# A change to a kernel

A Trainium2 kernel in raw Bass. Each change is traced through the code before it is run; then its result is given, and at the end why.

## The inputs

From the reference program:

~~~python
kernel_name = 'mk_vit_tower_d1_tok_img512_r4_83a207'
~~~

The reference program's inputs, by name, type and shape:

~~~text
x: float32 [64, 3, 112, 112]
L0_tok_W_patch: float32 [768, 128]
L0_tok_b_patch: float32 [128]
L0_tok_pos_embed: float32 [1, 49, 128]
L0_tok_W_coord: float32 [128, 8]
L0_tok_b_coord: float32 [8]
L0_tok_W_spinor: float32 [128, 4]
L0_tok_b_spinor: float32 [4]
L0_tok_W_embed: float32 [8, 128]
L0_tok_b_embed: float32 [128]
L0_tok_ln_gamma: float32 [128]
L0_tok_ln_beta: float32 [128]
L0_tok_W_out: float32 [128, 128]
L0_tok_b_out: float32 [128]
L0_attn_Lambda_re: float32 [128, 64]
L0_attn_Lambda_im: float32 [128, 64]
L0_attn_P: float32 [128, 64, 2]
L0_attn_B: float32 [128, 64, 2]
L0_attn_C: float32 [128, 64, 2]
L0_attn_D: float32 [128]
L0_attn_log_step: float32 [128]
L0_ffn_gate_w: float32 [8, 128]
L0_ffn_gate_b: float32 [8]
L0_ffn_sw1: float32 [2, 512, 128]
L0_ffn_sb1: float32 [2, 512]
L0_ffn_sw2: float32 [2, 128, 512]
L0_ffn_sb2: float32 [2, 128]
L0_ffn_rw1: float32 [8, 512, 128]
L0_ffn_rb1: float32 [8, 512]
L0_ffn_rw2: float32 [8, 128, 512]
L0_ffn_rb2: float32 [8, 128]
~~~

## The kernel

This version passes the check below. Parts that the changes do not touch are left out, as marked.

~~~python
from contextlib import ExitStack
import concourse.bass as bass
from concourse import mybir
F32 = mybir.dt.float32
F32R = mybir.dt.float32r
ALU = mybir.AluOpType
ACT = mybir.ActivationFunctionType
AX = mybir.AxisListType
B, C, IMG, P = 64, 3, 112, 16
NH = IMG // P
L = NH * NH
D = 128
DC, DS = 8, 4
N = 64
F = 512
FO = F // 128
NS, E = 2, 8
NX = NS + E
T = B * L
PAIR = 2 * L
NPAIR = B // 2
GP = 4
GT = GP * PAIR
NG = T // GT
TILES = 4
TI = B // TILES
TR = TI * NH
HR = TR // 2
KT = C * 2
HP = D // 2
CH = HP // TILES
CONV_H = 16
W_CONV = 2 * NX - D // CONV_H
W_OUT = 3
LN_EPS = 1e-5
KIND = 8
V_BPATCH, V_GAMMA, V_BETA, V_RB2 = 0, 1, 2, 3
V_SB2 = V_RB2 + E
V_B1 = V_SB2 + NS
NV = V_B1 + NX * FO
def tower(nc, x, W_patch, b_patch, pos_embed, W_coord, b_coord, W_spinor, b_spinor, W_embed, b_embed,
# ... lines 42 to 44 left out
    with ctx:
        base = (nc.sbuf_base + 31) // 32 * 32
        end = {}
        def place(name, shape, region, dt=F32):
            size = 4
            for n in shape[1:]:
                size *= n
            at = end[region]
            end[region] = (at + size + 31) // 32 * 32
            return nc.alloc_sbuf_tensor_at(name, shape, dt, offset=at)
        def region(name, start, size):
            end[name] = start
            return start + size
        def sem(name):
            return ctx.enter_context(nc.semaphore(name))
        at = base
        SA, SB_, SC, SH = 4 * F * NX * 4, PAIR * D * 4, 2 * NX * F * 4, NPAIR * D * 4
# ... lines 62 to 64 left out
        at = region("h", at, SH)
# ... lines 66 to 74 left out
        vrows = place("vrows", [NV, D], "su")
        prow = place("prow", [L, D], "su")
        wcrow = place("wcrow", [D, DC], "su")
        wcT = place("wcT", [DC, D], "su")
        we = place("we", [DC, D], "su")
        bccol = place("bccol", [DC, 1], "su")
        gwrow = place("gwrow", [E, D], "su")
# ... lines 82 to 86 left out
        lsraw = place("lsraw", [HP, 2], "su")
# ... lines 88 to 90 left out
        Wp = place("Wp", [128, KT, D], "a")
        wout = place("wout", [D, D], "a")
        wce = place("wce", [D, D], "a")
# ... lines 94 to 113 left out
        VR = place("VR", [128, HP, 2 * KIND], "b1")
        VQ = place("VQ", [128, HP, 2 * KIND], "b1")
# ... lines 116 to 119 left out
        RT = place("RT", [128, CH, L], "b1")
        QT = place("QT", [128, CH, L], "b1")
# ... lines 122 to 124 left out
        par = place("par", [128, 8, HP], "b1")
# ... lines 126 to 138 left out
        ident = place("ident", [128, 128], "k")
        wsp = place("wsp", [D, DS], "k")
        brow = place("brow", [1, 2, D], "su")
        bsp = place("bsp", [PAIR, DS], "k")
        gbb = place("gbb", [PAIR, E], "k")
        gwT = place("gwT", [D, E], "k")
        vcol = place("vcol", [D, NV], "k")
        posb = place("posb", [D, L], "k")
        sb2s = place("sb2s", [D, 1], "k")
        tan2 = place("tan2", [128, L], "k")
        tcol = place("tcol", [L, 1], "k")
        dft = place("dft", [L, 2 * L], "k")
# ... lines 151 to 159 left out
        sp = place("sp", [PAIR, 2 * GP, DS], "k")
        k0 = place("k0", [PAIR, 2 * GP], "k")
        none = place("none", [PAIR, GP], "k")
        ones = place("ones", [1, PAIR], "k", F32R)
        bhi = place("bhi", [1, 2, D], "k", F32R)
        blo = place("blo", [1, 2, D], "k", F32R)
        ksb = place("ksb", [L, D], "k")
        rev = place("rev", [PAIR, E], "k")
        assert end["k"] <= nc.sbuf_usable_end, (end["k"], nc.sbuf_usable_end)
        kpad = nc.dram_tensor("kpad", [2 * L, D], F32).ap()
        cwd = nc.dram_tensor("cwd", [NG, GP, E, PAIR], F32).ap()
        bank = [ctx.enter_context(nc.psum_tensor(f"bank{i}", [128, 512], F32)) for i in range(8)]
        ld_par, ld_tok, ld_vec = sem("ld_par"), sem("ld_tok"), sem("ld_vec")
        ld_x = [sem(f"ld_x{c}") for c in range(C)]
        ld_raw, ld_toep, ld_skip = sem("ld_raw"), sem("ld_toep"), sem("ld_skip")
        ld_cw = [sem(f"ld_cw{e}") for e in range(E)]
        st_zero, st_k, st_cw, st_out = sem("st_zero"), sem("st_k"), sem("st_cw"), sem("st_out")
        lsrep_ready, par_T, ls_T, vec_T = sem("lsrep_ready"), sem("par_T"), sem("ls_T"), sem("vec_T")
        wcT_ready, wce_T, tok_const, s2_ready = sem("wcT_ready"), sem("wce_T"), sem("tok_const"), sem("s2_ready")
        zero_ready, v_zeroed, pool_const = sem("zero_ready"), sem("v_zeroed"), sem("pool_const")
        bias_ready = sem("bias_ready")
        b_ready, sq_ready, rec_ready, r_ready, q_ready = (sem(n) for n in ("b_ready", "sq_ready", "rec_ready", "r_ready", "q_ready"))
        cauchy_done, kk_ready, at_ready, k_T, k_ready = (sem(n) for n in ("cauchy_done", "kk_ready", "at_ready", "k_T", "k_ready"))
        tp_done = [sem(f"tp_done{i}") for i in range(2)]
        tp_copied = [sem(f"tp_copied{i}") for i in range(2)]
# ... lines 185 to 189 left out
            [sem(f"{n}{i}") for i in range(2)] for n in
            ("xnT_done", "xnT_ready", "wout_done", "h_ready", "u_ready"))
        stats_ready, rstd_ready = ([sem(f"{n}{i}") for i in range(2)] for n in ("stats_ready", "rstd_ready"))
        w_T, w_hi, w_lo = sem("w_T"), sem("w_hi"), sem("w_lo")
        conv_done, conv_copied, conv_T, conv_read = sem("conv_done"), sem("conv_copied"), sem("conv_T"), sem("conv_read")
        stats2, rstd2, y_ready, y_T, yh_ready, yl_ready = (sem(n) for n in ("stats2", "rstd2", "y_ready", "y_T", "yh_ready", "yl_ready"))
        gate_done, lg_ready, exp_ready, cw_ready, cw_T, cwT_ready = (sem(n) for n in ("gate_done", "lg_ready", "exp_ready", "cw_ready", "cw_T", "cwT_ready"))
        up_done, act_done, split_done, down_done = sem("up_done"), sem("act_done"), sem("split_done"), sem("down_done")
        scaled, added, out_T, out_ready = sem("scaled"), sem("added"), sem("out_T"), sem("out_ready")
        block = ctx.enter_context(nc.Block())
        def weights(i, w1, w2):
            return w1[:, i, :] if i < NX else w2[:, i - NX, :, :].rearrange("p o d -> p (o d)")
        def pairs(k, half):
            return bass.ds(2 * GP * k + GP * half, GP)
        @block.sync
        def _(sp_):
            def load_x(k, c):
                src = x[bass.ds(TI * k, TI), c].rearrange("b (p i) w -> b p (i w)", p=NH)
                sp_.dma_start(Xc[c][:, :], src).then_inc(ld_x[c], 16)
            for c in range(C):
                load_x(0, c)
            sp_.wait_ge(zero_ready, 1)
            sp_.dma_start(kpad[L:2 * L, :], zeros[:, :]).then_inc(st_zero, 16)
            sp_.dma_start(skip[L - 1:L, :], D_.unsqueeze(0)).then_inc(ld_skip, 16)
            with sp_.Fori(1, TILES) as k:
                for c in range(C):
                    sp_.wait_ge(x_sorted[c], k)
                    load_x(k, c)
            sp_.wait_ge(bias_ready, 1)
            sp_.wait_ge(st_zero, 16)
            for dst, src in ((raw1[:, 0:NS * FO, :], sw1), (raw1[:, NS * FO:NX * FO, :], rw1)):
                sp_.dma_start(dst, src.rearrange("e (o p) d -> p (e o) d", p=128)).then_inc(ld_raw, 16)
            for dst, src in ((raw2[:, 0:NS, :], sw2), (raw2[:, NS:NX, :], rw2)):
                sp_.dma_start(dst, src.rearrange("e d f -> d e f")).then_inc(ld_raw, 16)
            sp_.wait_ge(st_zero, 16)
            def zero_block(b):
                dst = Tt[(1 - b) * L:(2 - b) * L, b * L:(b + 1) * L, :].rearrange("m l h -> m (l h)")
                sp_.dma_start(dst, kpad[L:2 * L, :].rearrange("l h -> (l h)").unsqueeze(0).broadcast_to([L, L * D])).then_inc(ld_toep, 16)
            zero_block(1)
            sp_.wait_ge(cauchy_done, TILES)
            zero_block(0)
            sp_.wait_ge(k_ready, 1)
            sp_.dma_start(kpad[0:L, :], ksb[:, :]).then_inc(st_k, 16)
            sp_.wait_ge(st_k, 16)
            for b in range(2):
                src = bass.AP(kpad.tensor, (L - 1) * D, [[D, L], [-D, L], [1, D]])
                sp_.dma_start(Tt[b * L:(b + 1) * L, b * L:(b + 1) * L, :], src).then_inc(ld_toep, 16)
            def routing(c, first):
                sp_.wait_ge(cwT_ready, c + 1)
                sp_.dma_start(cwd[bass.ds(c, 1)].rearrange("c g e t -> (c g e) t"), cwT[:, :]).then_inc(st_cw, 16)
                sp_.wait_ge(st_cw, 16 * (c + 1))
                for e in range(E):
                    if not first:
                        sp_.wait_ge(scaled, 9 * (c - 1) + e + 2)
                    src = cwd[bass.ds(c, 1), :, e, :].broadcast_to([128, GP, PAIR])
                    sp_.dma_start(cwb[:, e, :].rearrange("p (g t) -> p g t", g=GP), src).then_inc(ld_cw[e], 16)
            def store(c):
                sp_.wait_ge(out_ready, c + 1)
                dst = out.rearrange("b l d -> (b l) d")[bass.ds(GT * c, GT), :].rearrange("(p i) d -> i p d", p=GP)
                sp_.dma_start(dst, osb[:, :, :]).then_inc(st_out, 16)
            routing(0, True)
            with sp_.Fori(1, NG) as c:
                routing(c, False)
                store(c - 1)
            store(NG - 1)
            sp_.wait_ge(st_out, 16 * NG)
        @block.gpsimd
        def _(pool):
            nc.gpsimd.memset(skip[:, :], 0.0)
            nc.gpsimd.memset(zeros[:, :], 0.0).then_inc(zero_ready, 1)
            nc.gpsimd.memset(VR[:, :, :], 0.0)
            nc.gpsimd.memset(VQ[:, :, :], 0.0).then_inc(v_zeroed, 1)
            for e in range(E):
                nc.gpsimd.memset(rev[:, e:e + 1], float(E - e))
            nc.gpsimd.memset(none[:, :], 0.0)
            nc.gpsimd.memset(eps[:, :], LN_EPS)
            nc.gpsimd.memset(mhalf[:, :], -0.5).then_inc(pool_const, 1)
            pool.wait_ge(pool_const, 1)
            def inv_std(i, n):
                nc.gpsimd.tensor_tensor(rstd[i][:, 0:n], mv[i][:, 0:n, 1], eps[:, 0:n], ALU.add)
                pool.drain()
                return nc.gpsimd.tensor_tensor(rstd[i][:, 0:n], rstd[i][:, 0:n], mhalf[:, 0:n], ALU.pow)
            for k in range(TILES + 1):
                if k < TILES:
                    pool.wait_ge(rec_ready, k + 1)
                    pool.wait_ge(cauchy_done, k)
                    nc.gpsimd.tensor_tensor(QT[:, :, :], dT[:, :, :], bT[:, :, :], ALU.mult).then_inc(q_ready, 1)
                if k >= 1:
                    pool.wait_ge(stats_ready[1], k)
                    inv_std(1, 2 * GP).then_inc(rstd_ready[1], 1)
                if k < TILES:
                    pool.wait_ge(stats_ready[0], k + 1)
                    inv_std(0, 2 * GP).then_inc(rstd_ready[0], 1)
            def second_norm(c, first):
                pool.wait_ge(stats2, c + 1)
                if not first:
                    pool.wait_ge(y_ready, c)
                inv_std(0, GP)
                pool.drain()
                nc.gpsimd.tensor_tensor(shift[:, :], mv[0][:, 0:GP, 0], rstd[0][:, 0:GP], ALU.mult)
                pool.drain()
                nc.gpsimd.tensor_tensor(shift[:, :], none[:, :], shift[:, :], ALU.subtract).then_inc(rstd2, 1)
            def add_experts(c):
                for e in range(E):
                    pool.wait_ge(scaled, 9 * c + e + 2)
                    nc.gpsimd.tensor_tensor(acc[:, :], acc[:, :], tmp[e % 2][:, :], ALU.add).then_inc(added, 1)
                    pool.drain()
            second_norm(0, True)
            with pool.Fori(0, NG - 1) as c:
                second_norm(c + 1, False)
                add_experts(c)
            add_experts(NG - 1)
        @block.scalar
        def _(act):
            def load(dst, src, s):
                act.dma_start(dst, src).then_inc(s, 16)
            load(ident[:, :], c_ident, ld_par)
            load(lsraw[:, :], log_step.rearrange("(a b) -> a b", b=2), ld_par)
            for dst, src in ((praw, P_), (braw, B_), (craw, C_)):
                load(dst[:, :, :], src.rearrange("(a b) n t -> a (b n) t", b=2), ld_par)
            for dst, src in ((lre, Lambda_re), (lim, Lambda_im)):
                load(dst[:, :], src.rearrange("(a b) n -> a (b n)", b=2), ld_par)
            load(tan2[:, :], c_tan[0:1, :].broadcast_to([128, L]), ld_par)
            load(tcol[:, :], c_tan[1, :].unsqueeze(1), ld_par)
            load(dft[:, :], c_dft, ld_par)
            def rows(v):
                return v.unsqueeze(0)
            for at, src in ((V_BPATCH, rows(b_patch)), (V_GAMMA, rows(ln_gamma)), (V_BETA, rows(ln_beta)), (V_RB2, rb2),
                            (V_SB2, sb2), (V_B1, sb1.rearrange("e (o p) -> (e o) p", p=128)),
                            (V_B1 + NS * FO, rb1.rearrange("e (o p) -> (e o) p", p=128))):
                load(vrows[at:at + src.shape[0], :], src, ld_vec)
            load(prow[:, :], pos_embed[0], ld_vec)
            load(wcrow[:, :], W_coord, ld_vec)
            load(gwrow[:, :], gate_w, ld_vec)
            load(we[:, :], W_embed, ld_vec)
            load(bccol[:, :], b_coord.unsqueeze(1), ld_vec)
            load(Wp[:, :, :], W_patch.rearrange("(t p) d -> p t d", p=128), ld_tok)
            load(wsp[:, :], W_spinor, ld_tok)
            load(wout[:, :], W_out, ld_tok)
            load(brow[:, 0, :], rows(b_embed), ld_tok)
            load(brow[:, 1, :], rows(b_out), ld_tok)
            load(bsp[:, :], rows(b_spinor).broadcast_to([PAIR, DS]), ld_tok)
            load(gbb[:, :], rows(gate_b).broadcast_to([PAIR, E]), ld_tok)
            def copy_patches(k, t):
                for i, (lo, hi) in enumerate(((0, 4), (4, NH))):
                    act.wait_ge(tp_done[i], KT * k + t + 1)
                    nc.scalar.copy(patchT[:, t, lo:hi, :].rearrange("p w r -> p (w r)"),
                                   bank[i][:, 0:(hi - lo) * TR]).then_inc(tp_copied[i], 1)
            def sort_pixels(k, c):
                act.wait_ge(ld_x[c], 16 * (k + 1))
                nc.scalar.copy(Xr[c][:, :, :, :].rearrange("r w i j -> r i w j"),
                               Xc[c][:, :].rearrange("r (i w j) -> r i w j", i=P, w=NH)).then_inc(x_sorted[c], 1)
            def back(k):
                for half in range(2):
                    act.wait_ge(xnT_done[half], k + 1)
                    nc.scalar.activation(xnT[half][:, :], bank[7 - half][:, 0:GT], ACT.Identity, scale=vcol[:, V_GAMMA:V_GAMMA + 1],
                                         bias=vcol[:, V_BETA:V_BETA + 1]).then_inc(xnT_ready[half], 1)
            def back_out(k):
                for half in range(2):
                    act.wait_ge(wout_done[half], k + 1)
                    nc.scalar.copy(h[:, pairs(k, half), :].rearrange("p g d -> p (g d)"), bank[4 + half][0:PAIR, :]).then_inc(h_ready[half], 1)
            def tile(k, first, more):
                for t in range(KT):
                    copy_patches(k, t)
                    if t == 1:
                        act.wait_ge(b_ready, k + 1)
                        nc.scalar.activation(dT[:, :, :], bT[:, :, :], ACT.Square).then_inc(sq_ready, 1)
                    if t == 3 and not first:
                        back(k - 1)
                    if t == 5 and not first:
                        back_out(k - 1)
                    if t % 2 == 1 and more:
                        sort_pixels(k + 1, t // 2)
                for half in range(2):
                    act.wait_ge(a_done[half], k + 1)
                    nc.scalar.copy(xtok[half][:, :, :].rearrange("p g d -> p (g d)"), bank[6 - 4 * half][0:PAIR, :]).then_inc(xtok_ready[half], 1)
                act.wait_ge(cauchy_done, k + 1)
                nc.scalar.copy(kk[:, bass.ds(2 * CH * k, 2 * CH), :].rearrange("p c v -> p (c v)"),
                               bank[3][0:L, 0:2 * CH * KIND]).then_inc(kk_ready, 1)
            for c in range(C):
                sort_pixels(0, c)
            act.wait_ge(ls_T, 1)
            nc.scalar.activation(s2[:, :], bank[4][:, 0:HP], ACT.Exp, scale=-1.0).then_inc(s2_ready, 1)
            tile(0, True, True)
            with act.Fori(1, TILES - 1) as k:
                tile(k, False, True)
            tile(TILES - 1, False, False)
            def high_weights(lo, hi):
                for i in range(lo, hi):
                    act.wait_ge(w_T, i + 1)
                    nc.scalar.copy(weights(i, w1h, w2h), bank[i % 3][:, :]).then_inc(w_hi, 1)
            high_weights(0, W_OUT)
            act.wait_ge(k_T, 1)
            nc.scalar.copy(ksb[:, :], bank[3][0:L, 384:512]).then_inc(k_ready, 1)
            back(TILES - 1)
            back_out(TILES - 1)
            high_weights(W_OUT, NX)
            act.wait_ge(u_ready[0], TILES)
            act.wait_ge(u_ready[1], TILES)
            high_weights(NX, W_CONV)
            for i in range(D // CONV_H):
                act.wait_ge(conv_done, i + 1)
                if i >= 2:
                    act.wait_ge(conv_T, i - 1)
                nc.scalar.copy(cv[i % 2][:, :], bank[3 + 4 * (i % 2)][:, 0:4 * PAIR]).then_inc(conv_copied, 1)
                high_weights(W_CONV + i, W_CONV + i + 1)
            def norm(c, first):
                act.wait_ge(rstd2, c + 1)
                for g in range(GP):
                    last = nc.scalar.activation(yt[:, g, :], h[:, GP * c + g, :], ACT.Identity,
                                                scale=rstd[0][:, g:g + 1], bias=shift[:, g:g + 1])
                last.then_inc(y_ready, 1)
            def high_y(c, first):
                act.wait_ge(y_T, c + 1)
                if not first:
                    act.wait_ge(gate_done, c)
                    act.wait_ge(yl_ready, c)
                nc.scalar.copy(y32[:, :], bank[7][:, 0:GT])
                nc.scalar.copy(yh[:, bass.ds(GT * c, GT)], bank[7][:, 0:GT]).then_inc(yh_ready, 1)
            def exps(c):
                act.wait_ge(lg_ready, c + 1)
                nc.scalar.activation(pr[:, :, :], lg[:, :, :], ACT.Exp).then_inc(exp_ready, 1)
            def chunk(c, first, last):
                for e in range(NX):
# ... lines 414 to 419 left out
                    for o in range(FO):
                        act.wait_ge(up_done, FO * NX * c + FO * e + o + 1)
                        if o == 0 and not (first and e < 2):
                            act.wait_ge(split_done, 2 * (NX * c + e - 1))
                        b1 = vcol[:, V_B1 + FO * e + o:V_B1 + FO * e + o + 1]
                        gelu = nc.scalar.activation(gf[e % 2][:, o, :], bank[o][:, 0:GT], ACT.Gelu, bias=b1)
                        if o == FO - 1:
                            gelu = nc.scalar.activation(gh[e % 2][:, o, :], bank[o][:, 0:GT], ACT.Gelu, bias=b1)
                        gelu.then_inc(act_done, 1)
            norm(0, True)
            high_y(0, True)
            exps(0)
            chunk(0, True, False)
            with act.Fori(1, NG - 1) as c:
                chunk(c, False, False)
            chunk(NG - 1, False, True)
        @block.vector
        def _(dve):
            V = nc.vector
            dve.wait_ge(ld_par, 16 * 10)
            V.tensor_copy(lsrep[:, :, :], lsraw[:, :].unsqueeze(2).broadcast_to([HP, 2, N])).then_inc(lsrep_ready, 1)
            dve.wait_ge(par_T, 1)
            V.tensor_copy(par[:, :, :].rearrange("p a b -> p (a b)"), bank[3][:, :])
            dve.drain()
            Pr, Pi, Br, Bi, Cr, Ci, Lr, Li = (par[:, i, :] for i in range(8))
            V.tensor_scalar(a1[:, :], Lr, -1.0, 1e-4, ALU.mult, ALU.max)
            products = [(Cr, Br), (Ci, Bi), (Cr, Bi), (Ci, Br), (Cr, Pr), (Ci, Pi), (Cr, Pi), (Ci, Pr),
                        (Pr, Br), (Pi, Bi), (Pr, Bi), (Pi, Br), (Pr, Pr), (Pi, Pi)]
            for i, (p, q) in enumerate(products):
                V.tensor_tensor(prod[:, i, :], p, q, ALU.mult)
            V.memset(Vr[:, :, KIND - 1], 0.0)
            dve.drain()
            V.tensor_tensor(a2[:, :], a1[:, :], a1[:, :], ALU.mult)
            for i in range(7):
                V.tensor_tensor(Vr[:, :, i], prod[:, 2 * i, :], prod[:, 2 * i + 1, :], ALU.subtract if i in (1, 3, 5) else ALU.add)
            dve.drain()
            V.tensor_copy(Vq[:, :, 0:KIND:2], Vr[:, :, 1:KIND:2])
            V.tensor_scalar(Vq[:, :, 1:KIND:2], Vr[:, :, 0:KIND:2], -1.0, None, ALU.mult)
            dve.drain()
            dve.wait_ge(v_zeroed, 1)
            for b in range(2):
                rows_ = slice(64 * b, 64 * b + 64)
                V.tensor_copy(VR[rows_, :, KIND * b:KIND * (b + 1)], Vr[rows_, :, :])
                V.tensor_copy(VQ[rows_, :, KIND * b:KIND * (b + 1)], Vq[rows_, :, :])
            dve.wait_ge(vec_T, 1)
            dve.wait_ge(ld_vec, 16 * 12)
            V.tensor_copy(vcol[:, :], bank[5][:, 0:NV])
            V.tensor_copy(wcT[:, :], bank[5][0:DC, 128:256])
            V.tensor_copy(gwT[:, :], bank[5][:, 256:256 + E]).then_inc(wcT_ready, 1)
            dve.drain()
            V.tensor_scalar(posb[:, :], bank[5][:, 64:64 + L], vcol[:, V_BPATCH:V_BPATCH + 1], None, ALU.add)
            V.tensor_tensor(sb2s[:, :], vcol[:, V_SB2:V_SB2 + 1], vcol[:, V_SB2 + 1:V_SB2 + 2], ALU.add)
            dve.wait_ge(wce_T, 1)
            dve.wait_ge(ld_tok, 16 * 7)
            V.tensor_copy(wce[:, :], bank[6][:, 0:D])
            V.memset(ones[:, :].bitcast(F32), 1.0)
            V.tensor_tensor(brow[:, 0, :], brow[:, 0, :], bank[6][0:1, D:2 * D], ALU.add).then_inc(tok_const, 1)
            dve.drain()
            V.tensor_copy(bhi[:, :, :], brow[:, :, :])
            dve.drain()
            V.tensor_tensor(blo[:, :, :], brow[:, :, :], bhi[:, :, :].bitcast(F32), ALU.subtract).then_inc(bias_ready, 1)
            dve.wait_ge(s2_ready, 1)
            dve.wait_ge(pool_const, 1)
            dve.drain()
            def over_l(v, k):
                return v[:, bass.ds(CH * k, CH)].unsqueeze(2).broadcast_to([128, CH, L])
            def cauchy_b(k):
                if not isinstance(k, int) or k > 0:
                    dve.wait_ge(q_ready, k)
                V.tensor_tensor(bT[:, :, :], over_l(s2, k), tan2[:, :].unsqueeze(1).broadcast_to([128, CH, L]), ALU.mult)
                dve.drain()
                V.tensor_tensor(bT[:, :, :], bT[:, :, :], over_l(par[:, 7, :], k), ALU.subtract).then_inc(b_ready, 1)
            def cauchy_r(k, first):
                dve.wait_ge(sq_ready, k + 1)
                V.tensor_tensor(dT[:, :, :], dT[:, :, :], over_l(a2, k), ALU.add)
                dve.drain()
                V.reciprocal(dT[:, :, :], dT[:, :, :]).then_inc(rec_ready, 1)
                dve.drain()
                if not first:
                    dve.wait_ge(cauchy_done, k)
                V.tensor_tensor(RT[:, :, :], dT[:, :, :], over_l(a1, k), ALU.mult).then_inc(r_ready, 1)
            def token_stats(i, at, src):
                for g in range(GP):
                    V.bn_stats(st[i][:, at + g, :], src(g))
                dve.drain()
                for g in range(GP):
                    last = V.bn_aggr(mv[i][:, at + g, :], st[i][:, at + g, :])
                return last
            def evacuate_x(k, half, first):
                dve.wait_ge(proj_done[half], k + 1)
                if not first:
                    dve.wait_ge(a_done[half], k)
                V.tensor_tensor(xT[half][:, :].rearrange("p (b h w) -> p b h w", b=HR // NH, h=NH),
                                bank[2 + half][:, 0:GT].rearrange("p (w b h) -> p b h w", w=NH, h=NH),
                                posb[:, :].rearrange("p (h w) -> p h w", h=NH).unsqueeze(1).broadcast_to([D, HR // NH, NH, NH]),
                                ALU.add).then_inc(xT_ready[half], 1)
            def spinors(k):
                dve.wait_ge(a_done[1], k + 1)
                V.tensor_tensor(sp[:, :, :], bank[7][0:PAIR, GT:GT + 2 * GP * DS].rearrange("p (g s) -> p g s", s=DS),
                                bsp[:, :].unsqueeze(1).broadcast_to([PAIR, 2 * GP, DS]), ALU.add)
                dve.drain()
                V.tensor_tensor(sp[:, :, :], sp[:, :, :], sp[:, :, :], ALU.mult)
                dve.drain()
                V.tensor_reduce(k0[:, :], sp[:, :, :], AX.X, ALU.add)
                dve.drain()
# ... lines 525 to 534 left out
            def first_norm(k):
                dve.wait_ge(rstd_ready[0], k + 1)
                for half in range(2):
                    for g in range(GP):
                        n = GP * half + g
                        last = V.tensor_scalar(xe[half][:, g, :], xe[half][:, g, :], mv[0][:, n, 0:1], rstd[0][:, n:n + 1],
                                               ALU.subtract, ALU.mult)
                    last.then_inc(xn_ready[half], 1)
            def output_stats(k):
                for half in range(2):
                    dve.wait_ge(h_ready[half], k + 1)
                    last = token_stats(1, GP * half, lambda g: h[:, 2 * GP * k + GP * half + g, :])
                last.then_inc(stats_ready[1], 1)
            def conv_input(k):
                dve.wait_ge(rstd_ready[1], k + 1)
                for half in range(2):
                    for g in range(GP):
                        n = GP * half + g
                        p = 2 * GP * k + n
                        last = V.tensor_scalar(u[:, p, :], h[:, p, :], mv[1][:, n, 0:1], rstd[1][:, n:n + 1], ALU.subtract, ALU.mult)
                    last.then_inc(u_ready[half], 1)
            def at_roots():
# ... lines 557 to 559 left out
                def tt(o, a, b, op):
                    V.tensor_tensor(t[o], a, b, op)
# ... lines 562 to 577 left out
                tt(10, t[0], t[1], ALU.subtract)
                V.tensor_tensor(t[11], t[2], t[3], ALU.add).then_inc(at_ready, 1)
            def low_weights(lo, hi):
                for i in range(lo, hi):
                    dve.wait_ge(w_hi, i + 1)
                    V.tensor_tensor(weights(i, w1l, w2l), bank[i % 3][:, :], weights(i, w1h, w2h).bitcast(F32),
                                    ALU.subtract).then_inc(w_lo, 1)
            def tile(k, first, more):
                if not first:
                    first_norm(k - 1)
                cauchy_r(k, first)
                if not first:
                    output_stats(k - 1)
                for half in range(2):
                    evacuate_x(k, half, first)
                spinors(k)
                for half in range(2):
                    enhance(k, half)
                if more:
                    cauchy_b(k + 1)
                if not more:
                    at_roots()
                    first_norm(k)
                    low_weights(0, W_OUT)
                if not first:
                    conv_input(k - 1)
                dve.drain()
            cauchy_b(0)
            tile(0, True, True)
            with dve.Fori(1, TILES - 1) as k:
                tile(k, False, True)
            tile(TILES - 1, False, False)
            output_stats(TILES - 1)
            low_weights(W_OUT, W_OUT + 3)
            conv_input(TILES - 1)
            low_weights(W_OUT + 3, W_CONV)
            for i in range(D // CONV_H):
                low_weights(W_CONV + i, W_CONV + i + 1)
                dve.wait_ge(conv_T, i + 1)
                part = h[:, :, i * CONV_H:(i + 1) * CONV_H]
                V.tensor_tensor(part, part, bank[4 + i % 3][0:PAIR, :].rearrange("p (c g) -> p g c", c=CONV_H),
                                ALU.add).then_inc(conv_read, 1)
            dve.drain()
            def second_stats(c, first):
                if not first:
                    dve.wait_ge(y_ready, c)
                token_stats(0, 0, lambda g: h[:, GP * c + g, :]).then_inc(stats2, 1)
            def low_y(c):
                dve.wait_ge(yh_ready, c + 1)
                span = bass.ds(GT * c, GT)
                V.tensor_tensor(yl[:, span], y32[:, :], yh[:, span].bitcast(F32), ALU.subtract).then_inc(yl_ready, 1)
            def split(c, e, first):
                for p in range(2):
                    dve.wait_ge(act_done, FO * NX * c + FO * e + 2 * p + 2)
                    if p == 0 and not (first and e < 2):
                        dve.wait_ge(down_done, NX * c + e - 1)
                    span = slice(2 * p, 2 * p + 2)
                    own = slice(2 * p, 2 * p + 2 - p)
                    V.tensor_copy(gh[e % 2][:, own, :], gf[e % 2][:, own, :])
                    dve.drain()
                    V.tensor_tensor(gl[e % 2][:, span, :], gf[e % 2][:, span, :], gh[e % 2][:, span, :].bitcast(F32),
                                    ALU.subtract).then_inc(split_done, 1)
            def wide(v):
                return v[:, :].unsqueeze(2).broadcast_to([PAIR, GP, E])
            def gate_logits(c):
                dve.wait_ge(gate_done, c + 1)
                V.tensor_tensor(lg[:, :, :], bank[7][0:PAIR, 0:GP * E].rearrange("p (g e) -> p g e", e=E),
                                gbb[:, :].unsqueeze(1).broadcast_to([PAIR, GP, E]), ALU.add)
                dve.drain()
                V.tensor_reduce(red[:, :], lg[:, :, :], AX.X, ALU.max)
                dve.drain()
                V.tensor_tensor(lg[:, :, :], lg[:, :, :], wide(red), ALU.subtract).then_inc(lg_ready, 1)
            def rank_highest(src):
                V.tensor_reduce(red[:, :], src[:, :, :], AX.X, ALU.max)
                dve.drain()
                V.tensor_tensor(eq[:, :, :], src[:, :, :], wide(red), ALU.is_equal)
                dve.drain()
                V.tensor_tensor(rank[:, :, :], eq[:, :, :], rev[:, :].unsqueeze(1).broadcast_to([PAIR, GP, E]), ALU.mult)
                dve.drain()
            def pick_first(n):
                V.tensor_reduce(red[:, :], rank[:, :, :], AX.X, ALU.max)
                dve.drain()
                V.tensor_tensor(hot[n][:, :, :], rank[:, :, :], wide(red), ALU.is_equal)
                dve.drain()
# ... lines 662 to 670 left out
            def gate_second():
                pick_first(0)
                V.scalar_tensor_tensor(lg[:, :, :], hot[0][:, :, :], -2.0, pr[:, :, :], ALU.mult, ALU.add)
                dve.drain()
                rank_highest(lg)
            def gate_weights():
                pick_first(1)
                V.tensor_tensor(eq[:, :, :], hot[0][:, :, :], hot[1][:, :, :], ALU.add)
                dve.drain()
                V.tensor_tensor(cw[:, :, :], eq[:, :, :], pr[:, :, :], ALU.mult).then_inc(cw_ready, 1)
            def gate_rows(c, first):
                dve.wait_ge(cw_T, c + 1)
                if not first:
                    dve.wait_ge(st_cw, 16 * c)
                V.tensor_copy(cwT[:, :], bank[7][0:GP * E, 0:PAIR]).then_inc(cwT_ready, 1)
            def combine(c, unit, first):
                src = bank[4 + unit % 3][:, 0:GT]
                dve.wait_ge(down_done, NX * c + unit + 2)
                if unit == 0:
                    if not first:
                        dve.wait_ge(out_T, c)
                    V.tensor_scalar(acc[:, :], src, sb2s[:, 0:1], None, ALU.add).then_inc(scaled, 1)
                    return
                e = unit - 1
# ... lines 695 to 697 left out
                V.scalar_tensor_tensor(tmp[e % 2][:, :], src, vcol[:, V_RB2 + e:V_RB2 + e + 1], cwb[:, e, :],
                                       ALU.add, ALU.mult).then_inc(scaled, 1)
            def output(c, first):
                dve.wait_ge(out_T, c + 1)
                if not first:
                    dve.wait_ge(st_out, 16 * c)
                V.tensor_tensor(osb[:, :, :], bank[7][0:PAIR, :].rearrange("p (g d) -> p g d", g=GP),
                                h[:, bass.ds(GP * c, GP), :], ALU.add).then_inc(out_ready, 1)
            def chunk(c, first, second, last):
                for e in range(NX):
# ... lines 708 to 739 left out
            chunk(1, False, True, False)
            with dve.Fori(2, NG - 1) as c:
                chunk(c, False, False, False)
            chunk(NG - 1, False, False, True)
            combine(NG - 1, NX - 2, False)
            output(NG - 1, False)
        @block.tensor
        def _(pe):
            MM, TP = nc.tensor.matmul, nc.tensor.transpose
            def to_columns(dst, src):
                rows_ = src.shape[0]
                return TP(dst, src, ident[0:rows_, 0:rows_])
            pe.wait_ge(ld_par, 16 * 10)
            for i, src in enumerate((praw[:, :, 0], praw[:, :, 1], braw[:, :, 0], braw[:, :, 1], craw[:, :, 0], craw[:, :, 1],
                                     lre[:, :], lim[:, :])):
                last = to_columns(bank[3][:, i * HP:(i + 1) * HP], src)
            last.then_inc(par_T, 1)
            pe.wait_ge(lsrep_ready, 1)
            to_columns(bank[4][:, 0:HP], lsrep[:, :, :].rearrange("p b n -> p (b n)")).then_inc(ls_T, 1)
            pe.wait_ge(ld_vec, 16 * 12)
            to_columns(bank[5][:, 0:NV], vrows[:, :])
            to_columns(bank[5][:, 64:64 + L], prow[:, :])
            to_columns(bank[5][0:DC, 128:256], wcrow[:, :])
            to_columns(bank[5][:, 256:256 + E], gwrow[:, :]).then_inc(vec_T, 1)
            def transpose_patches(k, t, first):
                c, top = t // 2, t % 2
                if top == 0:
                    pe.wait_ge(x_sorted[c], k + 1)
                src = Xr[c][:, :, top * 8:top * 8 + 8, :].rearrange("r w i j -> r w (i j)")
                for i, (lo, hi) in enumerate(((0, 4), (4, NH))):
                    if not (first and t == 0):
                        pe.wait_ge(tp_copied[i], KT * k + t)
                    for w in range(lo, hi):
                        last = to_columns(bank[i][:, (w - lo) * TR:(w - lo + 1) * TR], src[:, w, :])
                    last.then_inc(tp_done[i], 1)
            def project(k, t, first):
                for i in range(2):
                    pe.wait_ge(tp_copied[i], KT * k + t + 1)
                if t == 0 and not first:
                    pe.wait_ge(xtok_ready[1], k)
                    pe.wait_ge(kk_ready, k)
                for half in range(2):
                    last = MM(bank[2 + half][:, 0:GT], Wp[:, t, :], patchT[:, t, :, half * HR:(half + 1) * HR],
                              start=t == 0, stop=t == KT - 1)
                    if t == KT - 1:
                        last.then_inc(proj_done[half], 1)
            def add_bias(dst, i):
                for n, part in enumerate((bhi, blo)):
                    MM(dst[0:PAIR, :], ones[:, :], part[:, i, :].unsqueeze(1).broadcast_to([1, GP, D]), start=n == 0, stop=False)
# ... lines 789 to 810 left out
            def transpose_norm(k, half):
                pe.wait_ge(xn_ready[half], k + 1)
                if half == 1:
                    pe.wait_ge(xtok_ready[0], k + 1)
                for g in range(GP):
                    last = to_columns(bank[7 - half][:, g * PAIR:(g + 1) * PAIR], xe[half][:, g, :])
                last.then_inc(xnT_done[half], 1)
            def project_out(k, half):
                pe.wait_ge(xnT_ready[half], k + 1)
                pe.wait_ge(xtok_used[half], k + 1)
                add_bias(bank[4 + half], 1)
                for g in range(GP):
                    last = MM(bank[4 + half][0:PAIR, g * D:(g + 1) * D], xnT[half][:, g * PAIR:(g + 1) * PAIR], wout[:, :],
                              start=False, stop=g == GP - 1)
                last.then_inc(wout_done[half], 1)
            def tile(k, first):
                for t in range(KT):
                    transpose_patches(k, t, first)
                    if t == 0 and first:
                        pe.wait_ge(wcT_ready, 1)
                        MM(bank[6][:, 0:D], wcT[:, :], we[:, :], start=True, stop=True)
                        MM(bank[6][0:1, D:2 * D], bccol[:, :], we[:, :], start=True, stop=True).then_inc(wce_T, 1)
                        pe.wait_ge(ld_tok, 16 * 7)
                    if t >= 1:
                        project(k, t - 1, first)
                    if t == 3 and not first:
                        for half in range(2):
                            transpose_norm(k - 1, half)
                    if t == 5 and not first:
                        for half in range(2):
                            project_out(k - 1, half)
                project(k, KT - 1, first)
                if first:
                    pe.wait_ge(tok_const, 1)
                    pe.wait_ge(bias_ready, 1)
                for half in range(2):
                    embed(k, half, first)
                cauchy(k)
# ... lines 849 to 851 left out
            def transpose_weights(lo, hi):
                for i in range(lo, hi):
                    if i >= 3:
                        pe.wait_ge(w_lo, i - 2)
                    for o in range(FO):
                        src = raw1[:, i * FO + o, :] if i < NX else raw2[:, i - NX, o * 128:(o + 1) * 128]
                        last = to_columns(bank[i % 3][:, o * 128:(o + 1) * 128], src)
                    last.then_inc(w_T, 1)
# ... lines 860 to 868 left out
            def transpose_conv(i):
                pe.wait_ge(conv_copied, i + 1)
                if i >= 3:
                    pe.wait_ge(conv_read, i - 2)
                for slot in range(4):
                    last = to_columns(bank[4 + i % 3][0:PAIR, slot * 128:(slot + 1) * 128], cv[i % 2][:, slot * PAIR:(slot + 1) * PAIR])
                last.then_inc(conv_T, 1)
# ... lines 876 to 881 left out
            MM(bank[3][0:L, 384:512], dft[:, L:2 * L], kt[:, 11, :], start=False, stop=False)
            MM(bank[3][0:L, 384:512], ident[0:L, 0:L], skip[:, :], start=False, stop=True).then_inc(k_T, 1)
            for half in range(2):
                transpose_norm(TILES - 1, half)
# ... lines 886 to 899 left out
            def transpose_y(c, first):
                pe.wait_ge(y_ready, c + 1)
                if first:
                    pe.wait_ge(conv_read, D // CONV_H)
                for g in range(GP):
                    last = to_columns(bank[7][:, g * PAIR:(g + 1) * PAIR], yt[:, g, :])
                last.then_inc(y_T, 1)
            def gate(c):
                pe.wait_ge(yh_ready, c + 1)
                for g in range(GP):
                    last = MM(bank[7][0:PAIR, g * E:(g + 1) * E], y32[:, g * PAIR:(g + 1) * PAIR], gwT[:, :], start=True, stop=True)
                last.then_inc(gate_done, 1)
            def transpose_cw(c):
                pe.wait_ge(cw_ready, c + 1)
                to_columns(bank[7][0:GP * E, 0:PAIR], cw[:, :, :].rearrange("p g e -> p (g e)")).then_inc(cw_T, 1)
            def three(dst, hi_w, lo_w, hi_x, lo_x, start, stop):
                MM(dst, hi_w, hi_x, start=start, stop=False)
                MM(dst, hi_w, lo_x, start=False, stop=False)
                return MM(dst, lo_w, hi_x, start=False, stop=stop)
            def up(c, e, first):
                tok = bass.ds(GT * c, GT)
                for o in range(FO):
                    if not (first and e == 0):
                        pe.wait_ge(act_done, FO * (NX * c + e - 1) + o + 1)
                    blk = slice(o * 128, (o + 1) * 128)
                    three(bank[o][:, 0:GT], w1h[:, e, blk], w1l[:, e, blk], yh[:, tok], yl[:, tok], True, True).then_inc(up_done, 1)
# ... lines 926 to 935 left out
            def output(c, last):
                pe.wait_ge(added, E * (c + 1))
                if not last:
                    pe.wait_ge(cwT_ready, c + 2)
                for g in range(GP):
                    last = TP(bank[7][0:PAIR, g * D:(g + 1) * D], acc[:, g * PAIR:(g + 1) * PAIR], ident[:, :])
                last.then_inc(out_T, 1)
# ... lines 943 to 972 left out
_INS = ["x", "L0_tok_W_patch", "L0_tok_b_patch", "L0_tok_pos_embed", "L0_tok_W_coord", "L0_tok_b_coord",
# ... lines 974 to 978 left out
def kernel(**inputs):
# ... lines 980 to 997 left out
    for name, a in arrays.items():
        args.append(nc.dram_tensor(name, a.shape, _mybir.dt.from_np(a.dtype), kind="ExternalInput").ap())
    args.append(nc.dram_tensor("out", (B, L, D), _mybir.dt.float32, kind="ExternalOutput").ap())
# ... lines 1001 to 1004 left out
~~~

## The check

Each version is built for the chip and then run in the instruction-level simulator with its race detector on. The run must end, and the outputs must be finite and agree with the reference within bounds. A version can fail by a data race, a semaphore race, a deadlock, NaN or inf, wrong values, a read of memory that it has not written, or a refusal by the build. The simulator fills memory that was never written with NaN and refuses most reads of bytes that still belong to an earlier tile. The race detector takes semaphore waits and drains, with what follows from them, as order. Queue order serves between TensorE's matmuls and transposes, except in the row-tile case below; on another engine it does not order a compute instruction's write after an earlier compute instruction's read, whatever the distance. It also counts as data races, when nothing orders them, two engines on one PSUM bank and 32-partition quadrant, reads included; two matmuls from different row tiles of one tiling mode into one bank and quadrant; and two Pool instructions in which different Q7 cores both read or both write the same 16 partitions, the cores being counted from each operand's start partition. A wait on an engine's compute instruction covers its earlier compute instructions. Most reads of SBUF or PSUM bytes last written under another tensor's name are refused, padding included.

## Change 1, to the kernel above

~~~diff
--- before.py
+++ after.py
@@ -169,7 +169,7 @@
         kpad = nc.dram_tensor("kpad", [2 * L, D], F32).ap()
         cwd = nc.dram_tensor("cwd", [NG, GP, E, PAIR], F32).ap()
         bank = [ctx.enter_context(nc.psum_tensor(f"bank{i}", [128, 512], F32)) for i in range(8)]
-        ld_par, ld_tok, ld_vec = sem("ld_par"), sem("ld_tok"), sem("ld_vec")
+        ld_par, ld_tok, ld_vec, ld_wp = sem("ld_par"), sem("ld_tok"), sem("ld_vec"), sem("ld_wp")
         ld_x = [sem(f"ld_x{c}") for c in range(C)]
         ld_raw, ld_toep, ld_skip = sem("ld_raw"), sem("ld_toep"), sem("ld_skip")
         ld_cw = [sem(f"ld_cw{e}") for e in range(E)]
@@ -199,6 +199,8 @@
         block = ctx.enter_context(nc.Block())
         def weights(i, w1, w2):
             return w1[:, i, :] if i < NX else w2[:, i - NX, :, :].rearrange("p o d -> p (o d)")
+        def rows(v):
+            return v.unsqueeze(0)
         def pairs(k, half):
             return bass.ds(2 * GP * k + GP * half, GP)
         @block.sync
@@ -206,8 +208,22 @@
             def load_x(k, c):
                 src = x[bass.ds(TI * k, TI), c].rearrange("b (p i) w -> b p (i w)", p=NH)
                 sp_.dma_start(Xc[c][:, :], src).then_inc(ld_x[c], 16)
+            def load(dst, src, s):
+                sp_.dma_start(dst, src).then_inc(s, 16)
             for c in range(C):
                 load_x(0, c)
+                if c == 0:
+                    load(lsraw[:, :], log_step.rearrange("(a b) -> a b", b=2), ld_par)
+                    load(Wp[:, :, :], W_patch.rearrange("(t p) d -> p t d", p=128), ld_wp)
+            load(tan2[:, :], c_tan[0:1, :].broadcast_to([128, L]), ld_tok)
+            load(wsp[:, :], W_spinor, ld_tok)
+            load(wout[:, :], W_out, ld_tok)
+            load(brow[:, 0, :], rows(b_embed), ld_tok)
+            load(brow[:, 1, :], rows(b_out), ld_tok)
+            load(bsp[:, :], rows(b_spinor).broadcast_to([PAIR, DS]), ld_tok)
+            load(tcol[:, :], c_tan[1, :].unsqueeze(1), ld_tok)
+            load(dft[:, :], c_dft, ld_tok)
+            load(gbb[:, :], rows(gate_b).broadcast_to([PAIR, E]), ld_tok)
             sp_.wait_ge(zero_ready, 1)
             sp_.dma_start(kpad[L:2 * L, :], zeros[:, :]).then_inc(st_zero, 16)
             sp_.dma_start(skip[L - 1:L, :], D_.unsqueeze(0)).then_inc(ld_skip, 16)
@@ -255,6 +271,17 @@
             sp_.wait_ge(st_out, 16 * NG)
         @block.gpsimd
         def _(pool):
+            def load(dst, src):
+                pool.dma_start(dst, src).then_inc(ld_vec, 16)
+            load(prow[:, :], pos_embed[0])
+            for at, src in ((V_BPATCH, rows(b_patch)), (V_GAMMA, rows(ln_gamma)), (V_BETA, rows(ln_beta)), (V_RB2, rb2),
+                            (V_SB2, sb2), (V_B1, sb1.rearrange("e (o p) -> (e o) p", p=128)),
+                            (V_B1 + NS * FO, rb1.rearrange("e (o p) -> (e o) p", p=128))):
+                load(vrows[at:at + src.shape[0], :], src)
+            load(wcrow[:, :], W_coord)
+            load(gwrow[:, :], gate_w)
+            load(we[:, :], W_embed)
+            load(bccol[:, :], b_coord.unsqueeze(1))
             nc.gpsimd.memset(skip[:, :], 0.0)
             nc.gpsimd.memset(zeros[:, :], 0.0).then_inc(zero_ready, 1)
             nc.gpsimd.memset(VR[:, :, :], 0.0)
@@ -301,35 +328,11 @@
             add_experts(NG - 1)
         @block.scalar
         def _(act):
-            def load(dst, src, s):
-                act.dma_start(dst, src).then_inc(s, 16)
-            load(ident[:, :], c_ident, ld_par)
-            load(lsraw[:, :], log_step.rearrange("(a b) -> a b", b=2), ld_par)
+            act.dma_start(ident[:, :], c_ident).then_inc(ld_par, 16)
             for dst, src in ((praw, P_), (braw, B_), (craw, C_)):
-                load(dst[:, :, :], src.rearrange("(a b) n t -> a (b n) t", b=2), ld_par)
+                act.dma_start(dst[:, :, :], src.rearrange("(a b) n t -> a (b n) t", b=2)).then_inc(ld_par, 16)
             for dst, src in ((lre, Lambda_re), (lim, Lambda_im)):
-                load(dst[:, :], src.rearrange("(a b) n -> a (b n)", b=2), ld_par)
-            load(tan2[:, :], c_tan[0:1, :].broadcast_to([128, L]), ld_par)
-            load(tcol[:, :], c_tan[1, :].unsqueeze(1), ld_par)
-            load(dft[:, :], c_dft, ld_par)
-            def rows(v):
-                return v.unsqueeze(0)
-            for at, src in ((V_BPATCH, rows(b_patch)), (V_GAMMA, rows(ln_gamma)), (V_BETA, rows(ln_beta)), (V_RB2, rb2),
-                            (V_SB2, sb2), (V_B1, sb1.rearrange("e (o p) -> (e o) p", p=128)),
-                            (V_B1 + NS * FO, rb1.rearrange("e (o p) -> (e o) p", p=128))):
-                load(vrows[at:at + src.shape[0], :], src, ld_vec)
-            load(prow[:, :], pos_embed[0], ld_vec)
-            load(wcrow[:, :], W_coord, ld_vec)
-            load(gwrow[:, :], gate_w, ld_vec)
-            load(we[:, :], W_embed, ld_vec)
-            load(bccol[:, :], b_coord.unsqueeze(1), ld_vec)
-            load(Wp[:, :, :], W_patch.rearrange("(t p) d -> p t d", p=128), ld_tok)
-            load(wsp[:, :], W_spinor, ld_tok)
-            load(wout[:, :], W_out, ld_tok)
-            load(brow[:, 0, :], rows(b_embed), ld_tok)
-            load(brow[:, 1, :], rows(b_out), ld_tok)
-            load(bsp[:, :], rows(b_spinor).broadcast_to([PAIR, DS]), ld_tok)
-            load(gbb[:, :], rows(gate_b).broadcast_to([PAIR, E]), ld_tok)
+                act.dma_start(dst[:, :], src.rearrange("(a b) n -> a (b n)", b=2)).then_inc(ld_par, 16)
             def copy_patches(k, t):
                 for i, (lo, hi) in enumerate(((0, 4), (4, NH))):
                     act.wait_ge(tp_done[i], KT * k + t + 1)
@@ -436,7 +439,7 @@
         @block.vector
         def _(dve):
             V = nc.vector
-            dve.wait_ge(ld_par, 16 * 10)
+            dve.wait_ge(ld_par, 16 * 7)
             V.tensor_copy(lsrep[:, :, :], lsraw[:, :].unsqueeze(2).broadcast_to([HP, 2, N])).then_inc(lsrep_ready, 1)
             dve.wait_ge(par_T, 1)
             V.tensor_copy(par[:, :, :].rearrange("p a b -> p (a b)"), bank[3][:, :])
@@ -470,7 +473,7 @@
             V.tensor_scalar(posb[:, :], bank[5][:, 64:64 + L], vcol[:, V_BPATCH:V_BPATCH + 1], None, ALU.add)
             V.tensor_tensor(sb2s[:, :], vcol[:, V_SB2:V_SB2 + 1], vcol[:, V_SB2 + 1:V_SB2 + 2], ALU.add)
             dve.wait_ge(wce_T, 1)
-            dve.wait_ge(ld_tok, 16 * 7)
+            dve.wait_ge(ld_tok, 16 * 9)
             V.tensor_copy(wce[:, :], bank[6][:, 0:D])
             V.memset(ones[:, :].bitcast(F32), 1.0)
             V.tensor_tensor(brow[:, 0, :], brow[:, 0, :], bank[6][0:1, D:2 * D], ALU.add).then_inc(tok_const, 1)
@@ -749,18 +752,13 @@
             def to_columns(dst, src):
                 rows_ = src.shape[0]
                 return TP(dst, src, ident[0:rows_, 0:rows_])
-            pe.wait_ge(ld_par, 16 * 10)
+            pe.wait_ge(ld_par, 16 * 7)
             for i, src in enumerate((praw[:, :, 0], praw[:, :, 1], braw[:, :, 0], braw[:, :, 1], craw[:, :, 0], craw[:, :, 1],
                                      lre[:, :], lim[:, :])):
                 last = to_columns(bank[3][:, i * HP:(i + 1) * HP], src)
             last.then_inc(par_T, 1)
             pe.wait_ge(lsrep_ready, 1)
             to_columns(bank[4][:, 0:HP], lsrep[:, :, :].rearrange("p b n -> p (b n)")).then_inc(ls_T, 1)
-            pe.wait_ge(ld_vec, 16 * 12)
-            to_columns(bank[5][:, 0:NV], vrows[:, :])
-            to_columns(bank[5][:, 64:64 + L], prow[:, :])
-            to_columns(bank[5][0:DC, 128:256], wcrow[:, :])
-            to_columns(bank[5][:, 256:256 + E], gwrow[:, :]).then_inc(vec_T, 1)
             def transpose_patches(k, t, first):
                 c, top = t // 2, t % 2
                 if top == 0:
@@ -827,12 +825,19 @@
                 for t in range(KT):
                     transpose_patches(k, t, first)
                     if t == 0 and first:
+                        pe.wait_ge(ld_wp, 16)
+                    if t >= 1:
+                        project(k, t - 1, first)
+                    if t == 3 and first:
+                        pe.wait_ge(ld_vec, 16 * 12)
+                        to_columns(bank[5][:, 0:NV], vrows[:, :])
+                        to_columns(bank[5][:, 64:64 + L], prow[:, :])
+                        to_columns(bank[5][0:DC, 128:256], wcrow[:, :])
+                        to_columns(bank[5][:, 256:256 + E], gwrow[:, :]).then_inc(vec_T, 1)
+                    if t == 5 and first:
                         pe.wait_ge(wcT_ready, 1)
                         MM(bank[6][:, 0:D], wcT[:, :], we[:, :], start=True, stop=True)
                         MM(bank[6][0:1, D:2 * D], bccol[:, :], we[:, :], start=True, stop=True).then_inc(wce_T, 1)
-                        pe.wait_ge(ld_tok, 16 * 7)
-                    if t >= 1:
-                        project(k, t - 1, first)
                     if t == 3 and not first:
                         for half in range(2):
                             transpose_norm(k - 1, half)
~~~

### Trace

1. The diff, in order.
 - Semaphores: adds `ld_wp`.
 - Block scope: `rows` becomes shared.
 - Sync: takes `lsraw` (`ld_par`), `Wp` (`ld_wp`) and nine loads on `ld_tok`: `tan2`, `wsp`, `wout`, two `brow` rows, `bsp`, `tcol`, `dft`, `gbb`.
 - Pool: takes the twelve `ld_vec` loads ahead of its memsets.
 - Scalar: keeps `ident`, `praw`, `braw`, `craw`, `lre`, `lim` on `ld_par`.
 - Vector: waits become `ld_par` 16*7 and `ld_tok` 16*9.
 - Tensor, setup: `ld_par` becomes 16*7, and the bank 5 transposes leave the preamble.
 - Tensor, `tile`: at t=0 waits `ld_wp`. The bank 5 transposes (`vec_T`) go to t=3, and the bank 6 matmuls (`wcT_ready`, `wce_T`) to t=5, after `project(k, t - 1)`.

2. Do the load counts match the waits? `ld_par`: `lsraw` 1, `ident` 1, three of `praw`/`braw`/`craw`, two of `lre`/`lim`, making 7, or 112. `ld_vec`: `prow` 1, seven `vrows` parts, then `wcrow`, `gwrow`, `we`, `bccol`, making 12, or 192. `ld_tok`: 9, or 144. `ld_wp`: 16. Every wait asks for the whole total, so no partial set of DMA completions can meet it. The Trainium skill's DMA page says only the full increment means the data has landed, and these waits respect that. The counts agree.

3. Does each moved buffer have a covering wait? `tan2` is read in `cauchy_b(0)`, after the vector queue's `dve.wait_ge(ld_tok, 16 * 9)`. `Wp` is read in `project`, after `pe.wait_ge(ld_wp, 16)` at t=0. `wout` and `dft` are read on the tensor queue after `pe.wait_ge(tok_const, 1)`, and `tok_const` is incremented behind the `ld_tok` wait. `we` and `bccol` are read at t=5, behind `ld_vec` at t=3. `at_roots` and `embed` are partly left out; their calls follow the same waits. The loads are plain copies without a cast or transpose, so sync and Pool may issue them. These reads are covered.

4. Which waits left together with the removed tensor blocks? Formerly t=0 held `pe.wait_ge(wcT_ready, 1)` before any `project`. `wcT_ready` is incremented by the vector engine after
 `V.tensor_copy(par[:, :, :].rearrange("p a b -> p (a b)"), bank[3][:, :])`,
 so that wait also ordered the copy out of bank 3 before later tensor writes there. It now stands at t=5.

5. Is the read of bank 3 still ordered before the first matmul into it? The setup transposes fill bank 3, eight blocks of 64 columns, 512 in all, and raise `par_T`. The vector engine waits `par_T` and copies the bank.
 The tensor queue goes on: `pe.wait_ge(lsrep_ready, 1)`, a transpose into bank 4, `transpose_patches(0, 0)`, `pe.wait_ge(ld_wp, 16)`, `transpose_patches(0, 1)`, then `project(0, 0)`.
 `project(0, 0)` waits `tp_copied[0]` and `tp_copied[1]` at 1. With first true it skips `xtok_ready` and `kk_ready`. For half 1 it writes `bank[3][:, 0:GT]` with `start` set.

6. Can another wait imply the `par` copy? `lsrep_ready` comes from the vector instruction before the `par_T` wait, so it covers only that copy into `lsrep` and earlier work. `x_sorted[0]` comes from the scalar engine after `ld_x[0]`. `tp_copied` comes from the scalar engine after `tp_done` and, in queue order, after `ls_T`; `ls_T` is a tensor increment. The scalar engine's first wait on vector work is `b_ready` at t=1, after `copy_patches(0, 1)`, while `project(0, 0)` needs only the copies of t=0. `ld_wp` is a DMA.
 No chain leads from the `par` copy to `project(0, 0)`. A vector read and a tensor write of the same bytes, bank 3 on all four quadrants, are unordered. The Trainium skill's PSUM page says the hardware does not arbitrate such a pair: bank and quadrant must be guarded by semaphore. In time the copy probably finishes long before, but the detector accepts waits and drains as order, not distance. This is a data race.

7. Does the first tile also make progress? The scalar engine performs `copy_patches(0, 0)` and `copy_patches(0, 1)`, leaving both `tp_copied` at 2, then stops at `act.wait_ge(b_ready, 1)`.
 `b_ready` is raised only in `cauchy_b`. The vector queue reaches `cauchy_b(0)` after `dve.wait_ge(vec_T, 1)` and `dve.wait_ge(wce_T, 1)`.
 The tensor queue at t=2 needs `tp_copied` at 2 and passes; `project(0, 1)` also needs 2 and passes. At t=3 `transpose_patches(0, 3)` comes first and needs `tp_copied` at 3. That needs `copy_patches(0, 2)`, which stands behind `b_ready`.
 `vec_T` is raised later in that same t=3 trip, and `wce_T` at t=5. So tensor waits for scalar, scalar for vector, vector for tensor. The cycle closes on every schedule; a middle tile and the last tile are never reached.

8. Do the other new placements add a fault? The bank 5 transposes are read by the vector engine after `vec_T`; bank 6 after `wce_T`. Bank 4 is read by the scalar `Exp` after `ls_T`, and its next visible writers follow later waits. Pool's DMA issue ahead of the memsets touches different buffers, and `zero_ready` and `v_zeroed` merely come later. Nothing further from these.

9. Weighing. Two faults stand. The deadlock at t=3 is certain on every schedule. The race over bank 3 is also independent of timing under an order-based detector, and its second access, `project(0, 0)` at t=1, runs before the queues lock. It can therefore be reported while the run is still moving; if the detector reported only after the run, the hang would show instead. The forecast is a data race on bank 3 between the `par` copy and the first projection matmul, with the deadlock close behind.

Verdict before the run: it fails with a data race (chance of passing: 2 in 100).

### Result

The version failed with a data race.

~~~text
PsumBankConflict: PSUM bank conflict (core 0): PE WRITE(bank3) and the earlier DVE READ(bank3) both use PSUM bank 3, partitions 0-31, and nothing orders them: the earlier instruction is DVE instruction #2 and engine PE is only synchronized with DVE instructions through #1.
Prior Instruction I-1269 : DVE TensorCopy wait:S[par_T]>=1 out=[dt.float32@par_110_set:[[512, 128], [1, 512]]] in=[dt.float32@bank3_set:[[512, 128], [1, 512]]] 
Current Instruction I-2704 :  PE Matmult out=[dt.float32@bank3_set:[[512, 128], [1, 392]]] in=[dt.float32@patchT_55_set+56:[[4704, 128], [112, 7], [1, 56]], dt.float32@Wp_78_set:[[768, 128], [1, 128]]] start_tensor_calc=True stop_tensor_calc=False tile_size=(128, 128) tile_position=(0, 0) 
~~~

## Trying a fix

Steps 5 and 6 found it: DVE #2 is the `par` copy, the PE write `project(0, 0)` into bank 3, and #1 the `lsrep` copy. A semaphore on the copy must precede that matmul. Step 7's cycle also needs `b_ready` awaited after copy t=5.

~~~diff
--- before.py
+++ after.py
@@ -171,4 +171,5 @@
         bank = [ctx.enter_context(nc.psum_tensor(f"bank{i}", [128, 512], F32)) for i in range(8)]
         ld_par, ld_tok, ld_vec, ld_wp = sem("ld_par"), sem("ld_tok"), sem("ld_vec"), sem("ld_wp")
+        par_read = sem("par_read")
         ld_x = [sem(f"ld_x{c}") for c in range(C)]
         ld_raw, ld_toep, ld_skip = sem("ld_raw"), sem("ld_toep"), sem("ld_skip")
@@ -355,5 +356,5 @@
                 for t in range(KT):
                     copy_patches(k, t)
-                    if t == 1:
+                    if t == (5 if first else 1):
                         act.wait_ge(b_ready, k + 1)
                         nc.scalar.activation(dT[:, :, :], bT[:, :, :], ACT.Square).then_inc(sq_ready, 1)
@@ -443,5 +444,5 @@
             V.tensor_copy(lsrep[:, :, :], lsraw[:, :].unsqueeze(2).broadcast_to([HP, 2, N])).then_inc(lsrep_ready, 1)
             dve.wait_ge(par_T, 1)
-            V.tensor_copy(par[:, :, :].rearrange("p a b -> p (a b)"), bank[3][:, :])
+            V.tensor_copy(par[:, :, :].rearrange("p a b -> p (a b)"), bank[3][:, :]).then_inc(par_read, 1)
             dve.drain()
             Pr, Pi, Br, Bi, Cr, Ci, Lr, Li = (par[:, i, :] for i in range(8))
@@ -827,4 +828,5 @@
                     if t == 0 and first:
                         pe.wait_ge(ld_wp, 16)
+                        pe.wait_ge(par_read, 1)
                     if t >= 1:
                         project(k, t - 1, first)
~~~

`par_read` rises when the copy ends, and the tensor queue waits for it before any projection. In the first tile all six patch copies now precede the scalar wait on `b_ready`, so tensor reaches `vec_T` at t=3 and `wce_T` at t=5, and vector reaches `cauchy_b(0)`. One semaphore more is taken. The remaining risk is a left-out line that leaned on the earlier order, for instance in `embed` or `cauchy`; a pass is likely. Chance of passing: 88 in 100.

The patched version passed the check.

The pass confirms the two waits together; no hunk was run alone, and the patched version was not run on a chip. Both faults are cured, though the first tile's `Square` now comes after its last patch copy. "must precede" and "needs" overstate: a `wcT_ready` wait before that matmul would also order the copy, provided that the bank 5 transposes, which raise `vec_T`, come before the wait; awaiting `b_ready` after copy t=4 would also break the cycle, and so would both setup blocks at t=2.

## Why change 1 failed

The deciding rule is the check's and the PSUM page's: two engines on one bank and quadrant need a semaphore order. Before change 1 the t=0 wait on `wcT_ready`, raised later on the vector queue, gave it.

A chip is exposed as well: the PSUM page says the hardware neither arbitrates nor stalls, and colliding reads mostly return wrong data. The deadlock would stop a chip regardless.

The trace in hindsight. The forecast was right. Step 6 decided it, and the deciding steps 5 and 6 hold. "In time the copy probably finishes long before" was a guess that the verdict did not need.

The result settles step 9's doubt: the race was reported first. Step 7's deadlock is true by the code, but no run showed it.

Step 3 rests in part on the left-out `embed` and `at_roots`, and step 8 speaks only of visible writers.

To carry over. When a setup block is moved later on a queue, list the waits that move with it and check which accesses of other engines they ordered before later ones, a read of a reused PSUM bank before the next write there among them. Then check whether the moved block's consumers stand in front of an increment that its new place needs.
